# A change to a kernel

A Trainium2 kernel in Tile for eight cores. Each change is traced through the code before it is run; then its result is given, and at the end why.

## The inputs

From the reference program:

~~~python
kernel_name = 'mk_vit_tower_d1_tok_img2048_r4_a6f3b7'
~~~

The reference program's inputs, by name, type and shape, before any split over the cores:

~~~text
x: bfloat16 [16, 192, 64, 2]
L0_tok_log_dt: bfloat16 [192]
L0_tok_B_ri: bfloat16 [192, 64, 2]
L0_tok_inv_A_real: bfloat16 [192, 64]
L0_tok_A_imag: bfloat16 [192, 64]
L0_attn_weight_qkv: bfloat16 [3072, 512]
L0_attn_weight_proj: bfloat16 [512, 2048]
L0_ffn_router_weight: bfloat16 [64, 512]
L0_ffn_router_bias: bfloat16 [64]
L0_ffn_expert_bias: bfloat16 [64, 512]
~~~

## The kernel

This version passes the check below.

~~~python
import math
from contextlib import ExitStack
import ml_dtypes
import numpy as np
from concourse import mybir
from concourse.libnrt import PhysicalAddress
from concourse.replica_groups import get_dma_mask_from_physical, logical_to_physical_core_id
from concourse.kernels.custom_comms.mesh import tile_mesh_alltoall_device, tile_mesh_allgather_device
F32 = mybir.dt.float32
I32 = mybir.dt.int32
I16 = mybir.dt.int16
BF16 = mybir.dt.bfloat16
ACT = mybir.ActivationFunctionType
ALU = mybir.AluOpType
AX = mybir.AxisListType
NCORE = 8
B, H, N, L = 16, 192, 64, 512
HL = H // NCORE
CB = B // NCORE
TOK = CB * H
NA = L // 128
NH, NKV, D = 16, 4, 128
E_ = 64
GROUPS = [list(range(8))]
TWO_PI = 2.0 * math.pi
SIN_SCALE = TWO_PI * (1.0 - 1e-6) / 65536.0
NEG = -1.0e30
EPS = 1e-5
def input_shard_spec():
    ax = ("core_a", "core_b", "hbm")
    return {
        "x": (None, ax, None, None),
        "L0_tok_log_dt": (ax,),
        "L0_tok_B_ri": (ax, None, None),
        "L0_tok_inv_A_real": (ax, None),
        "L0_tok_A_imag": (ax, None),
        "L0_attn_weight_qkv": (ax, None),
        "L0_attn_weight_proj": (None, ax),
    }
NW = HL * 128
NG = 2 * HL * NA
B1, B0 = 8, 16
HM = 16
NM = HM * (B1 + B0)
ND = (HL - HM) * 128
KF, KR = 100, 56
MAGIC = 12582912.0
MAGIC_TURN = MAGIC * 65536.0
def _route(arm):
    rank = arm.logical % NCORE
    phys = [logical_to_physical_core_id(arm.logical - rank + r, arm.node_id_4) for r in range(NCORE)]
    masks = [get_dma_mask_from_physical(p, phys[0]) for p in phys]
    return rank, PhysicalAddress.from_phys(phys[0], node_id=arm.node_id_4), masks
def _tables():
    bf = ml_dtypes.bfloat16
    df = np.zeros((KF, NW + NG), np.float32)
    dr = np.zeros((KR, NM + NG + ND), np.float32)
    for h in range(HL):
        for piece in range(3):
            row = 32 * piece + h
            df[row, NG + h * 128 : NG + (h + 1) * 128] = np.arange(128) - 64
            for g in range(2):
                o = g * HL * NA + h * NA
                df[row, o : o + NA] = 128.0 * np.arange(NA) + 64
        for piece in range(2):
            row = 32 * piece + h
            if h < HM:
                dr[row, h * B1 : (h + 1) * B1] = B0 * np.arange(B1)
                o = HM * B1 + h * B0
                dr[row, o : o + B0] = np.arange(B0)
            else:
                o = NM + NG + (h - HM) * 128
                dr[row, o : o + 128] = np.arange(128)
            for g in range(2):
                o = g * HL * NA + h * NA
                dr[row, NM + o : NM + o + NA] = 128.0 * np.arange(NA)
    df[96, NG:] = 1.0
    df[97, : HL * NA] = 1.0
    df[98, HL * NA : NG] = 1.0
    df[99, NG:] = 1.0
    off = np.zeros((128, 128), np.float32)
    q = 16384.0
    off[96, 0::2] = q
    off[97, 0::2], off[97, 1::2] = q, -q
    off[98, :] = 2 * q
    off[99] = MAGIC
    swap = np.zeros((128, 128), np.float32)
    swap[np.arange(128), np.arange(128) ^ 1] = 1.0
    ident = np.eye(128, dtype=np.float32)
    i = np.arange(128)
    mask0 = np.where(i[None, :] <= i[:, None], 0.0, NEG)
    mask1 = np.where(np.arange(64)[None, :] <= (i % 64)[:, None], 0.0, NEG)
    consts = np.concatenate([ident, off, swap, mask0, mask1], axis=1)
    return df.astype(bf), dr.astype(bf), consts.astype(bf)
def kernel(tc, ins, outs):
    nc = tc.nc
    out = outs[0]
    df_np, dr_np, consts_np = _tables()
    df_d = nc.inline_tensor(df_np)
    dr_d = nc.inline_tensor(dr_np)
    consts_d = nc.inline_tensor(consts_np)
    x, log_dt, B_ri = ins["x"], ins["L0_tok_log_dt"], ins["L0_tok_B_ri"]
    invA, A_im = ins["L0_tok_inv_A_real"], ins["L0_tok_A_imag"]
    wqkv, wproj = ins["L0_attn_weight_qkv"], ins["L0_attn_weight_proj"]
    wr, rb, eb = ins["L0_ffn_router_weight"], ins["L0_ffn_router_bias"], ins["L0_ffn_expert_bias"]
    V, G, A, T = nc.vector, nc.gpsimd, nc.scalar, nc.tensor
    with ExitStack() as st:
        const = st.enter_context(tc.tile_pool(name="const", bufs=1))
        big = st.enter_context(tc.tile_pool(name="big", bufs=1))
        psum = st.enter_context(tc.psum_pool(name="psum", bufs=1))
        ssm_cm = tc.tile_pool(name="ssm", bufs=1)
        ssm = ssm_cm.__enter__()
        def ps(shape, dt, tag, name):
            return psum.tile(shape, dt, tag=tag, bufs={"q": 2, "s": 4, "t": 1, "o": 1}[tag], name=name)
        aim_b = ssm.tile([HL, N], BF16, name="aim_b")
        inv_b = ssm.tile([HL, N], BF16, name="inv_b")
        ldt_b = ssm.tile([HL, 1], BF16, name="ldt_b")
        bri = ssm.tile([HL, N, 2], BF16, name="bri")
        cst = const.tile([128, 576], BF16, name="cst")
        df = ssm.tile([KF, NW + NG], BF16, name="df")
        dr = ssm.tile([KR, NM + NG + ND], BF16, name="dr")
        xin = ssm.tile([128, 3, N * 2], BF16, name="xin")
        wq_nat = ssm.tile([128, 3, 512], BF16, name="wq_nat")
        wp_nat = const.tile([128, 4, 256], BF16, name="wp_nat")
        wr_nat = const.tile([E_, 512], BF16, name="wr_nat")
        rb_t = const.tile([1, E_], BF16, name="rb_t")
        eb_t = const.tile([E_, 512], BF16, name="eb_t")
        nc.sync.dma_start(out=inv_b[:], in_=invA[:, :])
        A.dma_start(out=ldt_b[:], in_=log_dt[:].unsqueeze(1))
        nc.sync.dma_start(out=aim_b[:], in_=A_im[:, :])
        A.dma_start(out=cst[:, 0:256], in_=consts_d[:, 0:256])
        nc.sync.dma_start(out=wr_nat[:], in_=wr[:, :])
        nc.sync.dma_start(out=wq_nat[:], in_=wqkv[:, :].rearrange("(j p) f -> p j f", p=128))
        nc.sync.dma_start(out=dr[:], in_=dr_d[:, :])
        A.dma_start(out=bri[:], in_=B_ri[:, :, :])
        nc.sync.dma_start(out=df[:, 0:1216], in_=df_d[:, 0:1216])
        nc.sync.dma_start(
            out=xin[:],
            in_=x[:, :, :, :].rearrange("c h n r -> (c h) (n r)").rearrange("(j p) f -> p j f", p=128),
        )
        nc.sync.dma_start(out=df[:, 1216:], in_=df_d[:, 1216:])
        nc.sync.dma_start(out=cst[:, 256:], in_=consts_d[:, 256:])
        nc.sync.dma_start(out=wp_nat[:], in_=wproj[:, :].rearrange("(m p) e -> p m e", p=128))
        nc.sync.dma_start(out=rb_t[:], in_=rb[:].unsqueeze(0))
        nc.sync.dma_start(out=eb_t[:], in_=eb[:, :])
        ident = cst[:, 0:128]
        swap = cst[:, 256:384]
        mask0 = cst[:, 384:512]
        mask1 = cst[:, 512:576]
        epst = const.tile([128, 1], F32, name="epst")
        G.memset(epst[:], EPS)
        lr = ssm.tile([KR, 128], BF16, name="lr")
        G.memset(lr[:], 0.0)
        onesd = const.tile([128, 128], BF16, name="onesd")
        G.memset(onesd[:], 1.0 / L)
        ones = const.tile([1, 128], BF16, name="ones")
        G.memset(ones[:], 1.0)
        order = tc.manual_schedule(
            engines={mybir.EngineType.PE, mybir.EngineType.DVE, mybir.EngineType.Activation, mybir.EngineType.Pool}
        )
        order.__enter__()
        warm = ssm.tile([1, 1], F32, name="warm")
        A.activation(warm[:], epst[0:1], ACT.Exp)
        P2 = [HL, N, 2]
        def flat(t):
            return t.rearrange("h n r -> h (n r)")
        def two(ap):
            return ap.unsqueeze(2).broadcast_to(P2)
        dt = ssm.tile([HL, 1], F32, name="dt")
        A.activation(dt[:], ldt_b[:], ACT.Exp)
        eA = ssm.tile(P2, F32, name="eA")
        A.activation(eA[:], two(inv_b[:]), ACT.Exp)
        wrm = const.tile([E_, 1], F32, name="wrm")
        wrc = const.tile([E_, 512], BF16, name="wrc")
        A.activation(wrc[:], wr_nat[:], ACT.Copy, scale=-1.0 / L, accum_out=wrm[:])
        A.activation(wrc[:], wr_nat[:], ACT.Identity, bias=wrm[:])
        wsq = ssm.tile([128, 3], F32, name="wsq")
        wq_c = ssm.tile([128, 3, 512], BF16, name="wq_c")
        A.activation(wq_c[:, 0], wq_nat[:, 0], ACT.Copy, scale=1.0 / L, accum_out=wsq[:, 0:1])
        par = ssm.tile([HL, 5, N, 2], BF16, name="par")
        V.tensor_copy(par[:, 0], ldt_b[:].unsqueeze(2).broadcast_to(P2))
        V.tensor_copy(par[:, 1], two(inv_b[:]))
        V.tensor_copy(par[:, 2, :, 0], aim_b[:])
        V.tensor_scalar(par[:, 2, :, 1], aim_b[:], -1.0, None, op0=ALU.mult)
        lf = ssm.tile([128, 128], BF16, name="lf")
        V.tensor_copy(lf[:], cst[:, 128:256])
        f, fr, re = (ssm.tile(P2, F32, name=n) for n in ("f", "fr", "re"))
        V.tensor_scalar(re[:], eA[:], dt[:], -1.0, op0=ALU.mult, op1=ALU.mult)
        V.tensor_scalar(f[:], two(aim_b[:]), dt[:], 65536.0 / TWO_PI, op0=ALU.mult, op1=ALU.mult)
        rrem = ssm.tile(P2, F32, name="rrem")
        G.tensor_copy(lr[0:HL], flat(re[:]))
        G.tensor_tensor(flat(rrem[:]), flat(re[:]), lr[0:HL], op=ALU.subtract)
        G.tensor_copy(lr[32 : 32 + HL], flat(rrem[:]))
        G.tensor_copy(par[:, 3], two(bri[:, :, 0]))
        G.tensor_copy(par[:, 4, :, 0], bri[:, :, 1])
        G.tensor_scalar(par[:, 4, :, 1], bri[:, :, 1], -1.0, 1.0, op0=ALU.mult, op1=ALU.mult)
        V.tensor_scalar(fr[:], f[:], MAGIC_TURN, MAGIC_TURN, op0=ALU.add, op1=ALU.subtract)
        V.tensor_tensor(fr[:], f[:], fr[:], op=ALU.subtract)
        rem = fr
        for piece in range(3):
            view = lf[32 * piece : 32 * piece + HL, :]
            V.tensor_copy(view, flat(rem[:]))
            if piece < 2:
                nxt = ssm.tile(P2, F32, name=f"rem{piece}")
                V.tensor_tensor(flat(nxt[:]), flat(rem[:]), view, op=ALU.subtract)
                rem = nxt
        prT = ps([128, 5, HL], BF16, "o", "prT")
        for j in range(5):
            T.transpose(prT[:, j], flat(par[:, j]), ident[:HL, :HL])
        wrT = const.tile([128, NA, E_], BF16, name="wrT")
        tp = ps([128, NA, E_], BF16, "t", "tp3")
        for a in range(NA):
            T.transpose(tp[:, a, :], wrc[:, a * 128 : (a + 1) * 128], ident[:E_, :E_])
        def small(name, k=1, dtp=F32):
            return ssm.tile([128, k, HL] if k > 1 else [128, HL], dtp, name=name)
        dtT, eAT, pT = small("dtT"), small("eAT"), small("pT", 3)
        A.activation(dtT[:], prT[:, 0], ACT.Exp)
        A.activation(eAT[:], prT[:, 1], ACT.Exp)
        V.tensor_copy(pT[:], prT[:, 2:5])
        aimT, bT = pT[:, 0], pT[:, 1:3]
        yi = small("yi", 2, I32)
        reT = small("reT")
        V.tensor_tensor(reT[:], eAT[:], dtT[:], op=ALU.mult)
        V.scalar_tensor_tensor(yi[:, 0], aimT, 65536.0 / TWO_PI, dtT[:], op0=ALU.mult, op1=ALU.mult)
        V.scalar_tensor_tensor(yi[:, 1], aimT, 32768.0 / TWO_PI, dtT[:], op0=ALU.mult, op1=ALU.mult)
        th = small("th")
        A.activation(th[:], reT[:], ACT.Tanh, scale=-0.5)
        den, a2 = small("den"), small("a2")
        G.tensor_tensor(den[:], eAT[:], eAT[:], op=ALU.mult)
        G.tensor_tensor(a2[:], aimT, aimT, op=ALU.mult)
        G.tensor_tensor(den[:], den[:], a2[:], op=ALU.add)
        V.tensor_copy(wrT[:], tp[:])
        mm = ssm.tile([128, NM], F32, name="mm")
        gmag = ssm.tile([128, NG], F32, name="gmag")
        mag = ssm.tile([128, HL, B1, B0], BF16, name="mag")
        magf = mag[:].rearrange("p h b c -> p (h b c)")
        for o, n, dst in (
            (0, NM, mm[:]),
            (NM, NG, gmag[:]),
            (NM + NG, 512, magf[:, HM * 128 : HM * 128 + 512]),
            (NM + NG + 512, 512, magf[:, HM * 128 + 512 :]),
        ):
            pr = ps([128, 512], F32, "q", "pr")
            T.matmul(pr[:, :n], lr[:], dr[:, o : o + n], start=True, stop=True)
            A.activation(dst, pr[:, :n], ACT.Exp)
        m1 = mm[:, 0 : HM * B1].rearrange("p (h b) -> p h b", h=HM)
        m0 = mm[:, HM * B1 :].rearrange("p (h b) -> p h b", h=HM)
        for i in range(4):
            hs = slice(4 * i, 4 * i + 4)
            G.tensor_tensor(
                mag[:, hs],
                m1[:, hs].unsqueeze(3).broadcast_to([128, 4, B1, B0]),
                m0[:, hs].unsqueeze(2).broadcast_to([128, 4, B1, B0]),
                op=ALU.mult,
            )
        def low16(ap):
            return ap.bitcast(I16)[..., ::2]
        sn = ssm.tile([128, NW], BF16, name="sn")
        wst = ssm.tile([128, NW], BF16, name="wst")
        def phase(o, n):
            pf = ps([128, 512], F32, "s", "pf")
            T.matmul(pf[:, :n], lf[0:KF, :], df[:, o : o + n], start=True, stop=True)
            return pf
        pfs = {}
        def sine(i):
            pf = pfs.pop(i)
            A.activation(sn[:, i * 512 : (i + 1) * 512], low16(pf[:]), ACT.Sin, scale=SIN_SCALE)
        def weight(eng, i):
            s = slice(i * 512, (i + 1) * 512)
            eng.tensor_tensor(wst[:, s], magf[:, s], sn[:, s], op=ALU.mult)
        V.tensor_reduce(wsq[:, 1:3], wq_nat[:, 1:3], axis=AX.X, op=ALU.add)
        V.tensor_scalar(wsq[:, 1:3], wsq[:, 1:3], 1.0 / L, None, op0=ALU.mult)
        for j in range(3):
            V.tensor_scalar(wq_c[:, j], wq_nat[:, j], wsq[:, j : j + 1], None, op0=ALU.subtract)
        pfg = phase(0, NG)
        ti = ssm.tile([128, NG], I32, name="ti")
        V.tensor_copy(ti[:], pfg[:, :NG])
        A.preload_act_table(ACT.Sin)
        syh = small("syh", 2)
        A.activation(
            syh[:].rearrange("p k h -> p (k h)"),
            low16(yi[:].rearrange("p k h -> p (k h)")),
            ACT.Sin,
            scale=SIN_SCALE,
        )
        gsin = ssm.tile([128, NG], F32, name="gsin")
        A.activation(gsin[:], low16(ti[:]), ACT.Sin, scale=SIN_SCALE)
        pfs[0] = phase(NG, 512)
        sine(0)
        wq_mine = ssm.tile([128, NA, 384], BF16, name="wq_mine")
        for half in range(2):
            tp = ps([128, 2, 512], BF16, "to"[half], "tp")
            for k in range(2):
                for j in range(3):
                    a = half * 2 + k
                    T.transpose(tp[:, k, j * 128 : (j + 1) * 128], wq_c[:, j, a * 128 : (a + 1) * 128], ident)
            (A.copy if half else V.tensor_copy)(wq_mine[:, half * 2 : half * 2 + 2], tp[:, :, 0:384])
        wqT = big.tile([128, NCORE, NA, 384], BF16, name="wqT")
        rx = big.tile([128, NCORE, CB, NA, HL], BF16, name="rx")
        rr = big.tile([128, CB, NCORE, HL], BF16, name="rr")
        wpT = big.tile([128, NCORE, 2, 576], BF16, name="wpT")
        xch = tc.collective(replica_groups=GROUPS, shared_outs=[wqT[:], rx[:], rr[:], wpT[:]], sems=4)
        cc = xch.__enter__()
        def send(i, dst, src, **pattern):
            return i, cc.remote_dma_broadcast_einops(dst, src, remote_sem=cc.sems[i], **pattern)
        def receive(i, inc, dst):
            cc.wait_inc(cc.sems[i], inc, acquire=[dst])
        got_wq = send(
            0, wqT[:].rearrange("p r a e -> p r (a e)"), wq_mine[:].rearrange("p a e -> p (a e)"), repeat="R p f -> S p R f"
        )
        for i in (1, 2):
            pfs[i] = phase(NG + i * 512, 512)
        cT = [ssm.tile([128, B, HL], BF16, name=f"cs{r}") for r in range(2)]
        ct = ps([128, 3, 128], BF16, "o", "ct")
        for j in range(3):
            T.transpose(ct[:, j, :], xin[:, j], ident)
        pfs[3] = phase(NG + 3 * 512, 512)
        sine(1)
        A.copy(cT[0][:].rearrange("p c h -> p (c h)"), ct[:].rearrange("p j q -> p (j q)"))
        weight(G, 0)
        weight(G, 1)
        ct1 = ps([128, B, HL], F32, "t", "ct1")
        T.matmul(ct1[:], swap, cT[0][:], start=True, stop=True)
        for i in (4, 5):
            pfs[i] = phase(NG + i * 512, 512)
        sine(2)
        sine(3)
        A.copy(cT[1][:], ct1[:])
        sine(4)
        sine(5)
        A.preload_act_table_set("natural_log_exp_and_others")
        p, s2, t0 = small("p"), small("s2"), small("t0")
        sy, sh = syh[:, 0], syh[:, 1]
        V.tensor_scalar(p[:], th[:], 1.0, None, op0=ALU.add)
        V.scalar_tensor_tensor(den[:], th[:], 1.0, den[:], op0=ALU.subtract, op1=ALU.mult)
        V.reciprocal(den[:], den[:])
        def b2(ap):
            return ap.unsqueeze(1).broadcast_to([128, 2, HL])
        e1 = small("e1", 2)
        ma, mb, pp, bb, qq = small("ma", 2), small("mb", 2), small("pp", 2), small("bb", 2), small("qq", 2)
        V.scalar_tensor_tensor(bb[:], bT, 2.0, b2(den[:]), op0=ALU.mult, op1=ALU.mult)
        V.scalar_tensor_tensor(s2[:], sh, 2.0, sh, op0=ALU.mult, op1=ALU.mult)
        V.tensor_tensor(e1[:, 1], p[:], sy, op=ALU.mult)
        V.tensor_tensor(t0[:], s2[:], p[:], op=ALU.mult)
        gs = ssm.tile([128, 2, HL, NA], F32, name="gs")
        V.tensor_tensor(gs[:].rearrange("p g h a -> p (g h a)"), gmag[:], gsin[:], op=ALU.mult)
        V.scalar_tensor_tensor(e1[:, 0], th[:], 2.0, t0[:], op0=ALU.mult, op1=ALU.subtract)
        V.tensor_tensor(ma[:], e1[:], b2(eAT[:]), op=ALU.mult)
        V.tensor_tensor(mb[:], e1[:], b2(aimT), op=ALU.mult)
        V.tensor_tensor(pp[:, 0], ma[:, 0], mb[:, 1], op=ALU.subtract)
        V.tensor_tensor(pp[:, 1], mb[:, 0], ma[:, 1], op=ALU.add)
        V.tensor_tensor(ma[:], pp[:], b2(bb[:, 0]), op=ALU.mult)
        V.tensor_tensor(mb[:], pp[:], b2(bb[:, 1]), op=ALU.mult)
        V.tensor_tensor(qq[:, 0], ma[:, 0], mb[:, 1], op=ALU.subtract)
        V.tensor_tensor(qq[:, 1], mb[:, 0], ma[:, 1], op=ALU.add)
        xr = ssm.tile([128, 2, HL, NA], F32, name="xr")
        xi = ssm.tile([128, 2, HL, NA], F32, name="xi")
        g12 = ssm.tile([128, 2, HL, NA], F32, name="g12")
        for dst, k in ((xr, 0), (xi, 1)):
            V.tensor_tensor(
                dst[:],
                gs[:],
                qq[:, k].unsqueeze(1).unsqueeze(3).broadcast_to([128, 2, HL, NA]),
                op=ALU.mult,
            )
        V.tensor_tensor(g12[:, 0], xr[:, 0], xi[:, 1], op=ALU.add)
        V.tensor_tensor(g12[:, 1], xr[:, 1], xi[:, 0], op=ALU.subtract)
        u = ssm.tile([128, 2, HL, NA, B], BF16, name="u")
        def outer(eng, hg, r):
            hs = slice(hg * 8, hg * 8 + 8)
            cv = cT[r][:, :, hs].rearrange("p c h -> p h c").unsqueeze(2).broadcast_to([128, 8, NA, B])
            gv = g12[:, r, hs].unsqueeze(3).broadcast_to([128, 8, NA, B])
            eng.tensor_tensor(u[:, r, hs], cv, gv, op=ALU.mult)
        snd_h = big.tile([128, B, NA, HL], BF16, name="snd_h")
        snd_r = big.tile([128, B, HL], BF16, name="snd_r")
        sq = ssm.tile([128, 3, B, NA, 8], BF16, name="sq")
        def ssm_heads(hg):
            kp = ps([128, 8, NA, B], F32, "s", "kp")
            for h8 in range(8):
                h = hg * 8 + h8
                for r in range(2):
                    T.matmul(
                        kp[:, h8].rearrange("p a c -> p (a c)"),
                        wst[:, h * 128 : (h + 1) * 128],
                        u[:, r, h].rearrange("p a c -> p (a c)"),
                        start=r == 0,
                        stop=r == 1,
                    )
            hv = snd_h[:, :, :, hg * 8 : hg * 8 + 8]
            A.copy(hv.rearrange("p c a h -> p a c h"), kp[:].rearrange("p h a c -> p a c h"))
            return hv
        def norm_sums(hg, src, k, stt, o):
            for a in range(NA):
                T.matmul(
                    stt[:, k, :, o : o + 8], onesd[:], src[:, :, a],
                    start=a == 0, stop=a == NA - 1, skip_group_check=True,
                )
        def norm_scale(stt, hs):
            n = hs.stop - hs.start
            m2, var = (ssm.tile([128, B, n], F32, name=f"{k}{n}") for k in ("m2", "var"))
            A.activation(m2[:], stt[:, 0], ACT.Square)
            V.tensor_tensor(var[:], stt[:, 1], m2[:], op=ALU.subtract)
            A.activation(var[:], var[:], ACT.Ln, bias=epst[:])
            A.activation(snd_r[:, :, hs], var[:], ACT.Exp, scale=-0.5)
        outer(V, 0, 0)
        outer(G, 0, 1)
        outer(G, 2, 0)
        weight(G, 5)
        weight(V, 2)
        outer(V, 1, 0)
        outer(V, 1, 1)
        weight(V, 3)
        h0 = ssm_heads(0)
        weight(V, 4)
        outer(V, 2, 1)
        h1 = ssm_heads(1)
        sttA = ps([128, 2, B, 16], F32, "q", "sttA")
        sttB = ps([128, 2, B, 8], F32, "o", "sttB")
        norm_sums(0, h0, 0, sttA, 0)
        h2 = ssm_heads(2)
        for hg, hv in enumerate((h0, h1, h2)):
            V.tensor_tensor(sq[:, hg], hv, hv, op=ALU.mult)
        norm_sums(0, sq[:, 0], 1, sttA, 0)
        norm_sums(1, h1, 0, sttA, 8)
        norm_sums(1, sq[:, 1], 1, sttA, 8)
        norm_sums(2, h2, 0, sttB, 0)
        norm_sums(2, sq[:, 2], 1, sttB, 0)
        got_x = send(
            1, rx[:].rearrange("p s c a h -> p s (c a h)"), snd_h[:].rearrange("p (s c) a h -> p s (c a h)", c=CB),
            rearrange="R P S F -> S P R F",
        )
        pb, p1s = [[], []], []
        for i in range(2):
            for c in range(CB):
                t = const.tile([128, 4, 64], BF16, name=f"pb{c}{i}")
                G.memset(t[:], 0.0)
                pb[c].append(t)
        for g in range(NKV):
            t = const.tile([128, 2, CB, 192], BF16, name=f"p1_{g}")
            G.memset(t[:, :, 1, 0:64], 0.0)
            p1s.append(t)
        receive(*got_wq, wqT[:])
        norm_scale(sttA, slice(0, 16))
        norm_scale(sttB, slice(16, 24))
        got_r = send(2, rr[:], snd_r[:], rearrange="R p (S c) h -> S p c R h")
        receive(*got_x, rx[:])
        receive(*got_r, rr[:])
        wp_mine = big.tile([128, 2, 576], BF16, name="wp_mine")
        tp = ps([128, 2, 512], BF16, "t", "tp2")
        for k in range(2):
            for m in range(4):
                T.transpose(tp[:, k, m * 128 : (m + 1) * 128], wp_nat[:, m, k * 128 : (k + 1) * 128], ident)
        V.tensor_copy(wp_mine[:, :, 0:512], tp[:])
        rp = ps([128, 2, E_], F32, "s", "rp")
        for k in range(2):
            for m in range(4):
                T.matmul(rp[:, k], wp_nat[:, m, k * 128 : (k + 1) * 128], wrT[:, m], start=m == 0, stop=m == 3)
        A.copy(wp_mine[:, :, 512:576], rp[:])
        rbp = ps([128, E_], F32, "s", "rbp")
        T.matmul(rbp[:], ones[:], rb_t[:], start=True, stop=True)
        rbb = const.tile([128, E_], F32, name="rbb")
        A.copy(rbb[:], rbp[:])
        ssm_cm.__exit__(None, None, None)
        sb = st.enter_context(tc.tile_pool(name="sb", bufs=2, reuse_waits="tile"))
        xT = big.tile([128, NA, TOK], BF16, name="xT")
        rk = rr[:].rearrange("p c r h -> p c (r h)")
        rlo, rhi = rk[:, :, 0:128], rk[:, :, 128:192]
        rq = const.tile([128, 3], F32, name="rq")
        rhc = const.tile([1, CB, 64], BF16, name="rhc")
        def by_token(dst, src):
            for o, n, c, r, h in ((0, 192, 0, 0, 0), (256, 120, 1, 0, 0), (376, 8, 1, 5, 0), (192, 16, 1, 5, 8), (208, 48, 1, 6, 0)):
                if n < HL:
                    G.tensor_copy(dst[:, :, o : o + n], src[:, r, c, :, h : h + n])
                else:
                    G.tensor_copy(
                        dst[:, :, o : o + n].rearrange("p a (r h) -> p a r h", h=HL),
                        src[:, r : r + n // HL, c].rearrange("p r a h -> p a r h"),
                    )
        scale = 1.0 / math.sqrt(D)
        oT = big.tile([128, NH, TOK], BF16, name="oT")
        vs = []
        def project_v():
            for t in range(3):
                vp = ps([128, NKV, D], F32, "q", "vp")
                for a in range(NA):
                    T.matmul(vp[:], xT[:, a, t * 128 : (t + 1) * 128], wqT[:, 1::2, a, 256:384], start=a == 0, stop=a == NA - 1)
                vt = const.tile([128, NKV, D], BF16, name=f"v{t}")
                A.mul(vt[:], vp[:], rq[:, t : t + 1])
                vs.append(vt)
        qkv = []
        for g in range(NKV):
            q0 = const.tile([128, 4, CB, 128], BF16, name=f"q0_{g}")
            q1 = const.tile([128, CB, 4, 64], BF16, name=f"q1_{g}")
            kt = const.tile([128, TOK], BF16, name=f"kt_{g}")
            qkv.append((q0, q1, kt))
        def project(g, i):
            q0, q1, kt = qkv[g]
            blk = g * 6 + i
            pp = ps([128, TOK], F32, "q", "qkp")
            for a in range(NA):
                T.matmul(
                    pp[:].rearrange("p (c r h) -> p c r h", c=CB, r=NCORE),
                    wqT[:, blk // 3, a, (blk % 3) * 128 : (blk % 3 + 1) * 128],
                    rx[:, :, :, a].rearrange("p r c h -> p c r h"),
                    start=a == 0,
                    stop=a == NA - 1,
                )
            v = pp[:].rearrange("p (c s) -> p c s", c=CB)
            lo, hi = v[:, :, 0:128], v[:, :, 128:192]
            if i == 4:
                V.scalar_tensor_tensor(
                    kt[:].rearrange("p (k s) -> p k s", k=3)[:, 0:3:2], lo, scale, rlo, op0=ALU.mult, op1=ALU.mult
                )
                V.scalar_tensor_tensor(
                    kt[:, 128:256].rearrange("p (c s) -> p c s", c=CB), hi, scale, rhi, op0=ALU.mult, op1=ALU.mult
                )
            elif g == 0 and i < 3:
                eng = V.tensor_copy if i % 2 else A.copy
                eng(q0[:, i], lo)
                eng(q1[:, :, i], hi)
            elif i % 2:
                V.tensor_tensor(q0[:, i], lo, rlo, op=ALU.mult)
                V.tensor_tensor(q1[:, :, i], hi, rhi, op=ALU.mult)
            else:
                A.copy(q0[:, i], lo)
                A.copy(q1[:, :, i], hi)
                G.tensor_tensor(q0[:, i], q0[:, i], rlo, op=ALU.mult)
                G.tensor_tensor(q1[:, :, i], q1[:, :, i], rhi, op=ALU.mult)
        class Soft:
            def __init__(self, g, c):
                self.g, self.c = g, c
                self.nm = sb.tile([128, 6], F32, tag="nm", bufs=4, name="nm")
                self.ss = sb.tile([128, 6], F32, tag="ss", bufs=4, name="ss")
                self.rs = sb.tile([128, 6], F32, tag="rs6", bufs=4, name="rs6")
                self.p0 = sb.tile([128, 4, 128], BF16, tag="p0", bufs=4, name="p0")
            def scores0(self):
                q0, _, kt = qkv[self.g]
                ko = self.c * 192 + (0 if self.c == 0 else 64)
                s0 = self.s0 = ps([128, 4, 128], F32, "s", "s0")
                T.matmul(s0[:], ident, mask0.unsqueeze(1).broadcast_to([128, 4, 128]), start=True, stop=False)
                for i in range(4):
                    T.matmul(s0[:, i], q0[:, i, self.c], kt[:, ko : ko + 128], start=False, stop=i == 3)
                V.tensor_reduce(self.nm[:, 0:4], s0[:], axis=AX.X, op=ALU.max, negate=True)
            def scores1(self):
                _, q1, kt = qkv[self.g]
                c = self.c
                mo = 128 if c == 0 else 0
                s1_ = self.s1 = ps([128, 2, 192], F32, "s", "s1_")
                T.matmul(
                    s1_[:, :, mo : mo + 64], ident, mask1.unsqueeze(1).broadcast_to([128, 2, 64]),
                    start=True, stop=False, skip_group_check=True,
                )
                for i in range(2):
                    T.matmul(
                        s1_[:, i], q1[:, c, 2 * i : 2 * i + 2].rearrange("p i s -> p (i s)"), kt[:, c * 192 : c * 192 + 192],
                        start=False, stop=i == 1, skip_group_check=True,
                    )
                V.tensor_reduce(self.nm[:, 4:6], s1_[:], axis=AX.X, op=ALU.max, negate=True)
            def exps0(self):
                for i in range(4):
                    A.activation(
                        self.p0[:, i], self.s0[:, i], ACT.Exp, bias=self.nm[:, i : i + 1], accum_out=self.ss[:, i : i + 1]
                    )
            def exps1(self):
                for i in range(2):
                    A.activation(
                        p1s[self.g][:, i, self.c], self.s1[:, i], ACT.Exp,
                        bias=self.nm[:, 4 + i : 5 + i], accum_out=self.ss[:, 4 + i : 5 + i],
                    )
            def scale0(self):
                p0, rs = self.p0, self.rs
                V.reciprocal(rs[:, 0:4], self.ss[:, 0:4])
                for i in range(4):
                    if i < 3:
                        V.tensor_scalar(p0[:, i], p0[:, i], rs[:, i : i + 1], None, op0=ALU.mult)
                    else:
                        G.tensor_scalar(p0[:, i], p0[:, i], rs[:, i : i + 1], 1.0, op0=ALU.mult, op1=ALU.mult)
            def scale1(self):
                p1, rs, c = p1s[self.g], self.rs, self.c
                V.reciprocal(rs[:, 4:6], self.ss[:, 4:6])
                V.tensor_scalar(p1[:, 0, c], p1[:, 0, c], rs[:, 4:5], None, op0=ALU.mult)
                G.tensor_scalar(p1[:, 1, c], p1[:, 1, c], rs[:, 5:6], 1.0, op0=ALU.mult, op1=ALU.mult)
        def transposed(sm, between=lambda: None):
            g, c = sm.g, sm.c
            p0, p1f = sm.p0, p1s[g][:].rearrange("p i c t -> p i (c t)")
            pt = ps([128, 1024], BF16, "t", "pt")
            for i in range(4):
                T.transpose(pt[:, i * 128 : (i + 1) * 128], p0[:, i], ident)
            ko = 0 if c == 0 else 256
            for i in range(2):
                T.transpose(pt[:, 512 + i * 128 : 640 + i * 128], p1f[:, i, ko : ko + 128], ident)
            for i in range(2):
                T.transpose(pt[:, 768 + i * 128 : 896 + i * 128], p1f[:, i, 128:256], ident)
            pts = sb.tile([128, 768], BF16, tag="pts", bufs=3, name="pts")
            V.tensor_copy(pts[:], pt[:, 0:768])
            between()
            rows = slice(64 * c, 64 * c + 64)
            A.copy(pb[c][g % 2][rows], pt[rows, 768:1024].rearrange("p (i s) -> p i s", i=4))
            return pts
        def values(g, c, pts):
            og = oT[:, 4 * g : 4 * g + 4]
            op = ps([128, 4, 128], F32, "o", "op")
            T.matmul(op[:].rearrange("p i s -> p (i s)"), vs[2 * c][:, g], pts[:, 0:512], start=True, stop=True)
            A.copy(og[:, :, 256 * c : 256 * c + 128], op[:])
            op1 = ps([128, 4, 64], F32, "t", "op1")
            T.matmul(op1[:], vs[1][:, g], pb[c][g % 2][:], start=True, stop=False)
            T.matmul(op1[:], vs[2 * c][:, g], pts[:, 512:768].rearrange("p (i s) -> p i s", i=4), start=False, stop=True)
            V.tensor_copy(og[:, :, 128 + 64 * c : 192 + 64 * c], op1[:])
        every_all = wqT[:].rearrange("p r a e -> p (r a e)").rearrange("p (t r l) -> p t r l", t=3, r=NCORE)
        to0 = tc.collective(replica_groups=GROUPS, shared_outs=[wqT[:]], sems=3)
        lgs, accs = {}, {}
        def proj(t, heads, first=False):
            ts = slice(t * 128, (t + 1) * 128)
            if first:
                lgs[t] = ps([128, E_], F32, "s" if t == 1 else "q", "lg")
                if t < 2:
                    accs[t] = [(ps([128, 512], F32, "s" if t else "q", "acc"), 0, 512)]
                else:
                    accs[t] = [(ps([128, 256], F32, "s", f"acc{o}"), o, 256) for o in (0, 256)]
                for a in range(NA):
                    T.matmul(lgs[t][:], xT[:, a, ts], wrT[:, a], start=a == 0, stop=False, skip_group_check=True)
                    for acc, o, n in accs[t]:
                        if o <= a * 128 < o + n:
                            T.matmul(acc[:, a * 128 - o : (a + 1) * 128 - o], xT[:, a, ts], ident, start=a * 128 == o, stop=False)
            def logits(k):
                T.matmul(
                    lgs[t][:], oT[:, k, ts], wpT[:, k // 2, k % 2, 512:576], start=False, stop=k == NH - 1, skip_group_check=True
                )
            def rows(k, part):
                acc, o, n = part
                T.matmul(acc[:], oT[:, k, ts], wpT[:, k // 2, k % 2, o : o + n], start=False, stop=k == NH - 1)
            if len(accs[t]) == 1:
                for k in heads:
                    rows(k, accs[t][0])
                    logits(k)
            else:
                for part in accs[t]:
                    for k in heads:
                        rows(k, part)
                    if part is accs[t][0]:
                        for k in heads:
                            logits(k)
        def ffn(t):
            parts, lg = accs[t], lgs[t]
            w = lambda shape, name, dtp=F32: sb.tile(shape, dtp, tag=name, name=name)
            st6, mv, rs = w([128, 2, 6], "st6"), w([128, 2], "mv"), w([128, 1], "rs")
            for i, (acc, o, n) in enumerate(parts):
                V.bn_stats(st6[:, i], acc[:])
            V.bn_aggr(mv[:], st6[:, 0 : len(parts)])
            A.activation(rs[:], mv[:, 1:2], ACT.Ln, bias=epst[:])
            A.activation(rs[:], rs[:], ACT.Exp, scale=-0.5)
            yield
            lo, t8 = w([128, E_], "lo"), w([128, 8], "t8")
            V.scalar_tensor_tensor(lo[:], lg[:], rs[:], rbb[:], op0=ALU.mult, op1=ALU.add)
            V.max(t8[:], lo[:])
            nmx, e, z, e8, sk = w([128, 1], "nmx"), w([128, E_], "e"), w([128, 1], "z"), w([128, 8], "e8"), w([128, 1], "sk")
            V.tensor_scalar(nmx[:], t8[:, 0:1], -1.0, None, op0=ALU.mult)
            A.activation(e[:], lo[:], ACT.Exp, bias=nmx[:], accum_out=z[:])
            A.activation(e8[:], t8[:], ACT.Exp, bias=nmx[:], accum_out=sk[:])
            mr = w([128, E_], "mr")
            V.match_replace(mr[:], t8[:], lo[:], -3.0e38)
            yield
            rz, rsS, al, be = (w([128, 1], n) for n in ("rz", "rsS", "al", "be"))
            wf = w([128, E_], "wf", BF16)
            V.scalar_tensor_tensor(wf[:], mr[:], -2.9e38, e[:], op0=ALU.is_lt, op1=ALU.mult)
            V.reciprocal(rz[:], z[:])
            V.scalar_tensor_tensor(rsS[:], sk[:], rz[:], rs[:], op0=ALU.mult, op1=ALU.mult)
            yield
            wp_ = ps([E_, 128], BF16, "t", "wp_")
            T.transpose(wp_[:], wf[:], ident)
            wT = w([E_, 128], "wT", BF16)
            V.tensor_copy(wT[:], wp_[:])
            pe = ps([128, 512], F32, "o", "pe")
            T.matmul(pe[:], wT[:], eb_t[:], start=True, stop=True)
            V.tensor_scalar(al[:], rsS[:], 1.0, None, op0=ALU.add)
            V.scalar_tensor_tensor(be[:], rsS[:], -1.0, mv[:, 0:1], op0=ALU.mult, op1=ALU.mult)
            base = w([128, 512], "base")
            for acc, o, n in parts:
                A.activation(base[:, o : o + n], acc[:], ACT.Identity, scale=al[:], bias=be[:])
            yield
            mine = sb.tile([128, 512], BF16, tag="mine", bufs=3, name="mine")
            V.scalar_tensor_tensor(mine[:], pe[:], rz[:], base[:], op0=ALU.mult, op1=ALU.add)
            every = every_all[:, t]
            for arm in tc.SwitchCoreId([mybir.EngineType.Pool]):
                rank, pa, masks = _route(arm)
                if rank == 0:
                    if t == 0:
                        link.wait_entry_barrier(synchronizes=[wqT[:]])
                    link.wait_inc(link.sems[t], sum(m.bit_count() for m in masks[1:]), acquire=[every])
                else:
                    link.remote_dma(
                        every[:, rank], mine[:], remote_sem=link.sems[t],
                        pid=pa.pnc, routing_id=pa.rid, dma_engine_mask=masks[rank],
                    )
            ov = out[:, :, :].rearrange("(r c) h l -> c h r l", c=CB)
            for src, rs_ in ((mine[:].unsqueeze(1), slice(0, 1)), (every[:, 1:], slice(1, NCORE))):
                if t == 0:
                    nc.sync.dma_start(out=ov[0, 0:128, rs_], in_=src)
                elif t == 2:
                    nc.sync.dma_start(out=ov[1, 0:128, rs_], in_=src)
                else:
                    nc.sync.dma_start(out=ov[0, 128:192, rs_], in_=src[0:64])
                    nc.sync.dma_start(out=ov[1, 128:192, rs_], in_=src[64:128])
        def drain(gen):
            for _ in gen:
                pass
        for i in (0, 1, 2, 3, 4):
            project(0, i)
        q0, q1, _ = qkv[0]
        V.tensor_tensor(q0[:, 0:3], q0[:, 0:3], rlo.unsqueeze(1).broadcast_to([128, 3, CB, 128]), op=ALU.mult)
        V.tensor_tensor(q1[:, :, 0:3], q1[:, :, 0:3], rhi.unsqueeze(2).broadcast_to([128, CB, 3, 64]), op=ALU.mult)
        by_token(xT, rx)
        got_wp = send(
            3, wpT[:].rearrange("p r k e -> p r (k e)"), wp_mine[:].rearrange("p k e -> p (k e)"), repeat="R p f -> S p R f"
        )
        receive(*got_wp, wpT[:])
        xch.__exit__(None, None, None)
        A.copy(rhc[:], rhi[0:1])
        rqp = ps([128, 3], F32, "o", "rqp")
        for i, m in enumerate((rlo[0:1, 0], rhc[:].rearrange("p c s -> p (c s)"), rlo[0:1, 1])):
            T.matmul(rqp[:, i : i + 1], m, ones[0:1, 0:1], start=True, stop=True)
        A.copy(rq[:], rqp[:])
        def heads(t, a, b):
            return lambda: proj(t, range(a, b), first=a == 0)
        fill = [(lambda g=g, i=i: project(g, i)) for g in range(1, NKV) for i in (4, 0, 1, 2, 3)]
        fill += [heads(t, a, a + 3) for t in range(2) for a in (0, 3, 6, 9)]
        counts = [(3, 1), (1, 1), (2, 1), (1, 1), (2, 1), (1, 1), (1, 1), (2, 1)]
        def take(n):
            for _ in range(n):
                fill.pop(0)()
        units = [(g, c) for g in range(NKV) for c in range(CB)]
        sms = [Soft(*units[n]) for n in range(2)]
        sms[0].scores0()
        sms[0].scores1()
        sms[0].exps0()
        sms[0].exps1()
        take(2)
        sms[1].scores0()
        sms[1].scores1()
        for n, (g, c) in enumerate(units):
            last = n == len(units) - 1
            sm = sms[n]
            sm.scale0()
            sm.scale1()
            if n == 0:
                take(counts[n][0])
                project_v()
            if not last:
                sms[n + 1].exps0()
            if n:
                take(counts[n][0])
            if last:
                proj(0, range(12, 16))
                f0, f1, f2 = ffn(0), ffn(1), ffn(2)
            pts = transposed(sm)
            if not last:
                sms[n + 1].exps1()
            if n + 2 < len(units):
                sms.append(Soft(*units[n + 2]))
                sms[-1].scores0()
                sms[-1].scores1()
            if last:
                link = to0.__enter__()
                next(f0)
            take(counts[n][1])
            values(g, c, pts)
        next(f0)
        proj(1, range(12, 16))
        proj(2, range(0, 4), first=True)
        next(f0)
        next(f0)
        proj(2, range(4, 8))
        next(f1)
        next(f1)
        drain(f0)
        proj(2, range(8, 12))
        next(f1)
        proj(2, range(12, 16))
        next(f1)
        next(f2)
        drain(f1)
        drain(f2)
        to0.__exit__(None, None, None)
        order.__exit__(None, None, None)
~~~

## The check

Each version is built for the chip and then run in the instruction-level simulator with its race detector on. The run must end, and the outputs must be finite and agree with the reference within bounds. A version can fail by a data race, a semaphore race, a deadlock, NaN or inf, wrong values, a read of memory that it has not written, or a refusal by the build. The simulator fills memory that was never written with NaN and refuses most reads of bytes that still belong to an earlier tile. Tile gives a tile its slot at its first write; tiles of one tag take their slots in the order in which the code first writes them, while other ready work may be reordered; a deadlock over slots is found when the kernel is built.

## Change 1, to the kernel above

~~~diff
--- before.py
+++ after.py
@@ -204,7 +204,32 @@
                 nxt = ssm.tile(P2, F32, name=f"rem{piece}")
                 V.tensor_tensor(flat(nxt[:]), flat(rem[:]), view, op=ALU.subtract)
                 rem = nxt
-        prT = ps([128, 5, HL], BF16, "o", "prT")
+        wqT = big.tile([128, 3, NCORE, NA, 128], BF16, name="wqT")
+        rx = big.tile([128, NCORE, CB, NA, HL], BF16, name="rx")
+        rr = big.tile([128, CB, NCORE, HL], BF16, name="rr")
+        wpT = big.tile([128, NCORE, 2, 576], BF16, name="wpT")
+        xch = tc.collective(replica_groups=GROUPS, shared_outs=[wqT[:], rx[:], rr[:], wpT[:]], sems=6)
+        cc = xch.__enter__()
+        def send(i, dst, src, **pattern):
+            return i, cc.remote_dma_broadcast_einops(dst, src, remote_sem=cc.sems[i], **pattern)
+        def receive(i, inc, dst):
+            cc.wait_inc(cc.sems[i], inc, acquire=[dst])
+        wq_mine = ssm.tile([128, 3, NA, 128], BF16, name="wq_mine")
+        tps, got_wq = {}, []
+        def wq_turn(j):
+            tps[j] = ps([128, NA, 128], BF16, "oto"[j], "tp")
+            for a in range(NA):
+                T.transpose(tps[j][:, a], wq_c[:, j, a * 128 : (a + 1) * 128], ident)
+        def wq_send(j):
+            got_wq.append(
+                send(
+                    3 + j, wqT[:, j].rearrange("p r a e -> p r (a e)"), wq_mine[:, j].rearrange("p a e -> p (a e)"),
+                    repeat="R p f -> S p R f",
+                )
+            )
+        def centre(j):
+            V.tensor_scalar(wq_c[:, j], wq_nat[:, j], wsq[:, j : j + 1], None, op0=ALU.subtract)
+        prT = ps([128, 5, HL], BF16, "s", "prT")
         for j in range(5):
             T.transpose(prT[:, j], flat(par[:, j]), ident[:HL, :HL])
         wrT = const.tile([128, NA, E_], BF16, name="wrT")
@@ -213,6 +238,8 @@
             T.transpose(tp[:, a, :], wrc[:, a * 128 : (a + 1) * 128], ident[:E_, :E_])
         def small(name, k=1, dtp=F32):
             return ssm.tile([128, k, HL] if k > 1 else [128, HL], dtp, name=name)
+        centre(0)
+        wq_turn(0)
         dtT, eAT, pT = small("dtT"), small("eAT"), small("pT", 3)
         A.activation(dtT[:], prT[:, 0], ACT.Exp)
         A.activation(eAT[:], prT[:, 1], ACT.Exp)
@@ -229,6 +256,7 @@
         G.tensor_tensor(den[:], eAT[:], eAT[:], op=ALU.mult)
         G.tensor_tensor(a2[:], aimT, aimT, op=ALU.mult)
         G.tensor_tensor(den[:], den[:], a2[:], op=ALU.add)
+        V.tensor_copy(wq_mine[:, 0], tps[0][:])
         V.tensor_copy(wrT[:], tp[:])
         mm = ssm.tile([128, NM], F32, name="mm")
         gmag = ssm.tile([128, NG], F32, name="gmag")
@@ -245,7 +273,7 @@
             A.activation(dst, pr[:, :n], ACT.Exp)
         m1 = mm[:, 0 : HM * B1].rearrange("p (h b) -> p h b", h=HM)
         m0 = mm[:, HM * B1 :].rearrange("p (h b) -> p h b", h=HM)
-        for i in range(4):
+        def mag_outer(i):
             hs = slice(4 * i, 4 * i + 4)
             G.tensor_tensor(
                 mag[:, hs],
@@ -253,6 +281,10 @@
                 m0[:, hs].unsqueeze(2).broadcast_to([128, 4, B1, B0]),
                 op=ALU.mult,
             )
+        mag_outer(0)
+        wq_send(0)
+        mag_outer(1)
+        mag_outer(2)
         def low16(ap):
             return ap.bitcast(I16)[..., ::2]
         sn = ssm.tile([128, NW], BF16, name="sn")
@@ -270,9 +302,10 @@
             eng.tensor_tensor(wst[:, s], magf[:, s], sn[:, s], op=ALU.mult)
         V.tensor_reduce(wsq[:, 1:3], wq_nat[:, 1:3], axis=AX.X, op=ALU.add)
         V.tensor_scalar(wsq[:, 1:3], wsq[:, 1:3], 1.0 / L, None, op0=ALU.mult)
-        for j in range(3):
-            V.tensor_scalar(wq_c[:, j], wq_nat[:, j], wsq[:, j : j + 1], None, op0=ALU.subtract)
+        centre(1)
+        centre(2)
         pfg = phase(0, NG)
+        wq_turn(1)
         ti = ssm.tile([128, NG], I32, name="ti")
         V.tensor_copy(ti[:], pfg[:, :NG])
         A.preload_act_table(ACT.Sin)
@@ -286,32 +319,17 @@
         gsin = ssm.tile([128, NG], F32, name="gsin")
         A.activation(gsin[:], low16(ti[:]), ACT.Sin, scale=SIN_SCALE)
         pfs[0] = phase(NG, 512)
+        wq_turn(2)
+        V.tensor_copy(wq_mine[:, 1], tps[1][:])
+        wq_send(1)
+        mag_outer(3)
         sine(0)
-        wq_mine = ssm.tile([128, NA, 384], BF16, name="wq_mine")
-        for half in range(2):
-            tp = ps([128, 2, 512], BF16, "to"[half], "tp")
-            for k in range(2):
-                for j in range(3):
-                    a = half * 2 + k
-                    T.transpose(tp[:, k, j * 128 : (j + 1) * 128], wq_c[:, j, a * 128 : (a + 1) * 128], ident)
-            (A.copy if half else V.tensor_copy)(wq_mine[:, half * 2 : half * 2 + 2], tp[:, :, 0:384])
-        wqT = big.tile([128, NCORE, NA, 384], BF16, name="wqT")
-        rx = big.tile([128, NCORE, CB, NA, HL], BF16, name="rx")
-        rr = big.tile([128, CB, NCORE, HL], BF16, name="rr")
-        wpT = big.tile([128, NCORE, 2, 576], BF16, name="wpT")
-        xch = tc.collective(replica_groups=GROUPS, shared_outs=[wqT[:], rx[:], rr[:], wpT[:]], sems=4)
-        cc = xch.__enter__()
-        def send(i, dst, src, **pattern):
-            return i, cc.remote_dma_broadcast_einops(dst, src, remote_sem=cc.sems[i], **pattern)
-        def receive(i, inc, dst):
-            cc.wait_inc(cc.sems[i], inc, acquire=[dst])
-        got_wq = send(
-            0, wqT[:].rearrange("p r a e -> p r (a e)"), wq_mine[:].rearrange("p a e -> p (a e)"), repeat="R p f -> S p R f"
-        )
+        A.copy(wq_mine[:, 2], tps[2][:])
+        wq_send(2)
         for i in (1, 2):
             pfs[i] = phase(NG + i * 512, 512)
         cT = [ssm.tile([128, B, HL], BF16, name=f"cs{r}") for r in range(2)]
-        ct = ps([128, 3, 128], BF16, "o", "ct")
+        ct = ps([128, 3, 128], BF16, "t", "ct")
         for j in range(3):
             T.transpose(ct[:, j, :], xin[:, j], ident)
         pfs[3] = phase(NG + 3 * 512, 512)
@@ -319,7 +337,7 @@
         A.copy(cT[0][:].rearrange("p c h -> p (c h)"), ct[:].rearrange("p j q -> p (j q)"))
         weight(G, 0)
         weight(G, 1)
-        ct1 = ps([128, B, HL], F32, "t", "ct1")
+        ct1 = ps([128, B, HL], F32, "o", "ct1")
         T.matmul(ct1[:], swap, cT[0][:], start=True, stop=True)
         for i in (4, 5):
             pfs[i] = phase(NG + i * 512, 512)
@@ -395,13 +413,13 @@
                     stt[:, k, :, o : o + 8], onesd[:], src[:, :, a],
                     start=a == 0, stop=a == NA - 1, skip_group_check=True,
                 )
-        def norm_scale(stt, hs):
-            n = hs.stop - hs.start
-            m2, var = (ssm.tile([128, B, n], F32, name=f"{k}{n}") for k in ("m2", "var"))
-            A.activation(m2[:], stt[:, 0], ACT.Square)
-            V.tensor_tensor(var[:], stt[:, 1], m2[:], op=ALU.subtract)
+        def norm_scale():
+            m2, var = (ssm.tile([128, B, HL], F32, name=k) for k in ("m2", "var"))
+            for stt, hs in ((sttA, slice(0, 16)), (sttB, slice(16, 24))):
+                A.activation(m2[:, :, hs], stt[:, 0], ACT.Square)
+                V.tensor_tensor(var[:, :, hs], stt[:, 1], m2[:, :, hs], op=ALU.subtract)
             A.activation(var[:], var[:], ACT.Ln, bias=epst[:])
-            A.activation(snd_r[:, :, hs], var[:], ACT.Exp, scale=-0.5)
+            A.activation(snd_r[:], var[:], ACT.Exp, scale=-0.5)
         outer(V, 0, 0)
         outer(G, 0, 1)
         outer(G, 2, 0)
@@ -439,9 +457,9 @@
             t = const.tile([128, 2, CB, 192], BF16, name=f"p1_{g}")
             G.memset(t[:, :, 1, 0:64], 0.0)
             p1s.append(t)
-        receive(*got_wq, wqT[:])
-        norm_scale(sttA, slice(0, 16))
-        norm_scale(sttB, slice(16, 24))
+        for j in range(3):
+            receive(*got_wq[j], wqT[:, j])
+        norm_scale()
         got_r = send(2, rr[:], snd_r[:], rearrange="R p (S c) h -> S p c R h")
         receive(*got_x, rx[:])
         receive(*got_r, rr[:])
@@ -483,7 +501,7 @@
             for t in range(3):
                 vp = ps([128, NKV, D], F32, "q", "vp")
                 for a in range(NA):
-                    T.matmul(vp[:], xT[:, a, t * 128 : (t + 1) * 128], wqT[:, 1::2, a, 256:384], start=a == 0, stop=a == NA - 1)
+                    T.matmul(vp[:], xT[:, a, t * 128 : (t + 1) * 128], wqT[:, 2, 1::2, a], start=a == 0, stop=a == NA - 1)
                 vt = const.tile([128, NKV, D], BF16, name=f"v{t}")
                 A.mul(vt[:], vp[:], rq[:, t : t + 1])
                 vs.append(vt)
@@ -500,7 +518,7 @@
             for a in range(NA):
                 T.matmul(
                     pp[:].rearrange("p (c r h) -> p c r h", c=CB, r=NCORE),
-                    wqT[:, blk // 3, a, (blk % 3) * 128 : (blk % 3 + 1) * 128],
+                    wqT[:, blk % 3, blk // 3, a],
                     rx[:, :, :, a].rearrange("p r c h -> p c r h"),
                     start=a == 0,
                     stop=a == NA - 1,
@@ -606,7 +624,7 @@
             T.matmul(op1[:], vs[1][:, g], pb[c][g % 2][:], start=True, stop=False)
             T.matmul(op1[:], vs[2 * c][:, g], pts[:, 512:768].rearrange("p (i s) -> p i s", i=4), start=False, stop=True)
             V.tensor_copy(og[:, :, 128 + 64 * c : 192 + 64 * c], op1[:])
-        every_all = wqT[:].rearrange("p r a e -> p (r a e)").rearrange("p (t r l) -> p t r l", t=3, r=NCORE)
+        every_all = wqT[:].rearrange("p j r a e -> p (j r a e)").rearrange("p (t r l) -> p t r l", t=3, r=NCORE)
         to0 = tc.collective(replica_groups=GROUPS, shared_outs=[wqT[:]], sems=3)
         lgs, accs = {}, {}
         def proj(t, heads, first=False):
@@ -704,14 +722,16 @@
         def drain(gen):
             for _ in gen:
                 pass
-        for i in (0, 1, 2, 3, 4):
+        for i in (0, 1, 2):
             project(0, i)
         q0, q1, _ = qkv[0]
         V.tensor_tensor(q0[:, 0:3], q0[:, 0:3], rlo.unsqueeze(1).broadcast_to([128, 3, CB, 128]), op=ALU.mult)
         V.tensor_tensor(q1[:, :, 0:3], q1[:, :, 0:3], rhi.unsqueeze(2).broadcast_to([128, CB, 3, 64]), op=ALU.mult)
+        project(0, 3)
+        project(0, 4)
         by_token(xT, rx)
         got_wp = send(
-            3, wpT[:].rearrange("p r k e -> p r (k e)"), wp_mine[:].rearrange("p k e -> p (k e)"), repeat="R p f -> S p R f"
+            0, wpT[:].rearrange("p r k e -> p r (k e)"), wp_mine[:].rearrange("p k e -> p (k e)"), repeat="R p f -> S p R f"
         )
         receive(*got_wp, wpT[:])
         xch.__exit__(None, None, None)
~~~

### Trace

1. Hunks in diff order.
- `wqT`, `rx`, `rr`, `wpT`, `xch` and the helpers move up. `wqT` becomes `[128, 3, NCORE, NA, 128]`, sems go 4 to 6, `wq_mine` becomes `[128, 3, NA, 128]`. `prT` moves from tag "o" to "s".
- `centre(0)` and `wq_turn(0)` run before `dtT`; the copy into `wq_mine[:, 0]` comes before the `wrT` copy.
- The `mag` loop becomes `mag_outer(i)`, with `wq_send(0)` after the first.
- `centre(1)`, `centre(2)`, `wq_turn(1)`, `wq_turn(2)`, `wq_send(1)`, `mag_outer(3)`, `wq_send(2)` are spread around `sine(0)`.
- `ct` goes to tag "t", `ct1` to "o".
- `norm_scale` merges two calls; three receives replace one.
- `project_v`, `project` and `every_all` take the new layout.
- `project(0, 3)` and `project(0, 4)` follow the two V products; the `wp` send uses semaphore 0.

2. Names. `wq_turn` and `centre` need `wq_c`, `wsq`, `wq_nat`: all exist before the par block. `small` is defined before `dtT` as before. `wq_turn` stores into `tps[j]` and does not rebind `tp`, so `V.tensor_copy(wrT[:], tp[:])` still reads tp3. `m1`, `m0` precede the first `mag_outer`. No name is read unbound.

3. Is `wq_c[:, 0]` centred with the right mean? `A.activation(wq_c[:, 0], ..., scale=1.0 / L, accum_out=wsq[:, 0:1])` writes the mean early on ACT. `centre(0)` reads that column and overwrites the scratch; Tile orders the RAW and WAW. The later reduce and scaling touch only `wsq[:, 1:3]`, and `centre(1)`, `centre(2)` follow them. Each of the three columns is final at its read.

4. PSUM tag "o" (one slot): tps[0], tps[2], ct1, sttB, rqp, and so on. The reader of tps[0] is the V copy into `wq_mine[:, 0]`, which stands after the yi products and before the `wrT` copy. tps[2] is read by `A.copy(wq_mine[:, 2], ...)` after `sine(0)`; ct1 by `A.copy(cT[1][:], ct1[:])`.
Tag "t" (one slot): tp3, tps[1], ct, tp2. Readers: V `wrT` copy, V copy into `wq_mine[:, 1]`, ACT copy into cT[0].

5. Can PE, V and ACT wait in a ring under the manual order? PE: prT, tp3, tps[0], four pr, pfg, tps[1], pfs0, tps[2], pfs1, pfs2, ct, pfs3, ct1, pfs4, pfs5. tps[1] needs the `wrT` copy; V reaches it after the pT copy (prT, already done) and the tps[0] copy. Between that and the wq_mine[1] copy V runs the centring and the `ti` copy, which needs pfg, issued on PE before tps[1]. tps[2] needs only the tps[0] copy. ct needs the wq_mine[1] copy, whose source PE has finished by then. ct1 needs the ACT copy of tps[2], behind `sine(0)`, which needs pfs0, earlier on PE. No edge points forward.

6. Tag "s" (four slots): prT, pfg, pfs0, pfs1, then pfs2 in prT's slot, pfs3 in pfg's, pfs4 in pfs0's, pfs5 in pfs1's. prT is released by the two Exp activations and the pT copy, all long before. pfs4 needs `sine(0)`, pfs5 needs `sine(1)`; ACT reaches `sine(1)` after the wq_mine[2] copy, and pfs1 was written earlier. sine(2) and sine(3) need pfs2 and pfs3, issued before. Afterwards kp, rp, rbp follow as before. The ring is one longer at the head and still drains.

7. Does the Pool queue stall something that feeds its own sends? Pool: mag_outer(0), send 0, mag_outer(1), mag_outer(2), send 1, mag_outer(3), send 2, weight(G, 0), weight(G, 1). Send 0 waits the V copy of tps[0]; the V products before it need eAT and dtT, not Pool results of the mag group. The den and a2 operations precede on Pool. Send 1 waits V, which waits pfg from lf and df. Send 2 waits ACT after `sine(0)`. `magf` for heads 12 to 15 is written by mag_outer(3) before `weight(V, 3)`, a tracked cross-engine dependency; `weight(G, 0)` needs heads 0 to 3 only. Across cores, a send needs peers to have entered; `xch.__enter__()` stands ahead of any send on each core. No ring.

8. Semaphores. wq pieces use `3 + j`, so 3, 4, 5; x uses 1, r uses 2, wp uses 0. With `sems=6` the largest index 5 fits. Each has one send and one `wait_inc` with the count that its own send returned. The Trainium skill's DMA page warns that two transfers in flight on one semaphore can satisfy a wait early; here none is shared. Whether six sems cost anything elsewhere does not show; the NeuronCore has 256.

9. Shapes and layout of the sends. `wqT[:, j]` is [128, 8, 4, 128], viewed as p r (a e) with 512 elements; `wq_mine[:, j]` is [128, 4, 128], viewed as 512. Match. Partitions stay in dim 0. `project` formerly read core blk//3, columns (blk%3)*128; now j = blk%3, r = blk//3. For blk 0: (0, 0); blk 10: (1, 3); blk 22: (1, 7), the same rows. `project_v` used 256:384 of odd cores, now `wqT[:, 2, 1::2, a]`, [128, 4, 128]: 512 columns, one bank. V blocks 6g+5 give core 2g+1, j = 2. Values agree.

10. `every_all`: 3*8*4*128 = 12288 = 3*8*512. Remote writes into wqT are still entered after the same point. All `project` and `project_v` reads precede `to0.__enter__()` in program order. The region for t = 0 is now the j = 0 plane, but `shared_outs=[wqT[:]]` covers the whole tile.

11. Does an ssm buffer get reused under a send? `wq_mine` was in ssm before too, and is the same 3072 bytes per partition. The `sb` pool opens after `ssm_cm.__exit__` with per-tile waits, and Tile's releases depend on all accessors, the sends included. The sends are also earlier than before.

12. `norm_scale`: m2 and var total 2 * 1536 bytes, equal to the former 2 * (1024 + 512). sttA [128, 2, 16, 16] feeds m2 columns 0 to 16, sttB columns 16 to 24; Ln then reads all 24, each written. V takes one PSUM input (`stt[:, 1]`) and one SBUF input. `snd_r` is written whole before send 2. Legal.

13. Moved projections. `project(0, 3)` takes `elif i % 2`, writing q0[:, 3] alone; the V product covers 0:3, written by projects 0 to 2. kt comes from project 4 before `scores0`. With two "q" slots, project 2 reuses project 0's after ACT copies, project 3 reuses project 1's after V copies, project 4 reuses project 2's after ACT copies. V waits at the products for rr, already received. Nothing circular.

14. PSUM hardware rules: tps tiles are 1024 bytes, bf16 transposes in even aligned runs; the transposes overwrite and do not accumulate. Copies read them whole, ordered by Tile. ct1 as fp32 is 1536 bytes with start=True. GpSimd touches no PSUM.

15. Weighing: no fault follows from the printed lines. The riskiest new access is PE's write of tps[2] into the single "o" bank; it closes on `V.tensor_copy(wq_mine[:, 0], tps[0][:])`, earlier in V's order than anything depending on tps[2]. The remaining doubt lies in the collective's internals with an earlier entry and three partial acquires. The forecast is a pass.

Verdict before the run: it passes the check (chance of passing: 82 in 100).

### Result

The version passed the check.

## Why change 1 passed

A near version read memory that it had not written, or went out of bounds:

~~~text
concourse.bass_interp.WorkerFailure: Worker process crashed during simulation: 1 (exit code 1), 2 (exit code 1), 4 (exit code 1), 5 (exit code 1), 6 (exit code 1), 7 (exit code 1)
Worker 1 raised RuntimeError: Attempt to read data for sbuf tensor wq_mine_195 (id: 42) accessed memory that's uninitialized
(The other workers' errors are in this exception's `raised`, and on stderr.)
~~~

From that version to this one:

~~~diff
--- before.py
+++ after.py
@@ -274,9 +274,5 @@
         m1 = mm[:, 0 : HM * B1].rearrange("p (h b) -> p h b", h=HM)
         m0 = mm[:, HM * B1 :].rearrange("p (h b) -> p h b", h=HM)
-        for i in range(4):
-            if i == 1:
-                wq_send(0)
-            elif i == 3:
-                wq_send(1)
+        def mag_outer(i):
             hs = slice(4 * i, 4 * i + 4)
             G.tensor_tensor(
@@ -286,4 +282,8 @@
                 op=ALU.mult,
             )
+        mag_outer(0)
+        wq_send(0)
+        mag_outer(1)
+        mag_outer(2)
         def low16(ap):
             return ap.bitcast(I16)[..., ::2]
@@ -322,4 +322,6 @@
         wq_turn(2)
         V.tensor_copy(wq_mine[:, 1], tps[1][:])
+        wq_send(1)
+        mag_outer(3)
         sine(0)
         A.copy(wq_mine[:, 2], tps[2][:])
@@ -730,5 +732,5 @@
         by_token(xT, rx)
         got_wp = send(
-            3, wpT[:].rearrange("p r k e -> p r (k e)"), wp_mine[:].rearrange("p k e -> p (k e)"), repeat="R p f -> S p R f"
+            0, wpT[:].rearrange("p r k e -> p r (k e)"), wp_mine[:].rearrange("p k e -> p (k e)"), repeat="R p f -> S p R f"
         )
         receive(*got_wp, wpT[:])
~~~

The easiest place to break was the second push of `wq_mine`. `wq_send(1)` reads `wq_mine[:, 1]`, whose only writer is `V.tensor_copy(wq_mine[:, 1], tps[1][:])`. Tile derives a read-after-write wait from the accesses in the order the code writes them, so a send written ahead of its copy gets no wait on that copy.

This version writes that copy first, then `wq_send(1)`, then `mag_outer(3)`. The other pieces keep the same order: the copy into `wq_mine[:, 0]` stands before `mag_outer(0)` and `wq_send(0)`, and `A.copy(wq_mine[:, 2], tps[2][:])` stands directly before `wq_send(2)`.

In the near version the loop called `wq_send(1)` at `elif i == 3`, ahead of `wq_turn(1)` and of the copy. Its run stopped on "accessed memory that's uninitialized" for `wq_mine_195`. The message names no slice; it is `wq_mine[:, 1]` by elimination, because only the three sends read the tile, and in both versions piece 0 is copied before its send and piece 2 just before its own. Splitting the loop into `mag_outer(i)` lets the send stand after its copy and still ahead of the last mag product. The diff also moves the `wp` send from semaphore 3, which piece 0 uses, to semaphore 0; the reported read of unwritten source bytes does not turn on that line.

The rule comes from the code's order and Tile's dependency tracking; the message confirms it. The chip itself was not run.

The trace in hindsight. The forecast was right. Step 7 decided it with "Send 1 waits V", but it assumed that the copy is written before the send and never quoted that order.

Step 5, "tps[2] needs only the tps[0] copy": its transposes also read `wq_c[:, 2]`, written by `centre(2)`.

Step 11, "The sends are also earlier than before": piece 2 still follows `sine(0)`, an ACT copy and all four mag products.

Step 13, "writing q0[:, 3] alone": it also writes `q1[:, :, 3]`. "already received": `cc.wait_inc` by default executes nothing; the V products, now the first readers of `rr`, wait for the count.

Step 15 named `tps[2]` riskiest; the near failure was the send order. The pass settles its doubt about early entry and partial acquires in the simulator only.

To carry over. When a send is split into pieces and moved up among other work, check for each piece that the copy filling its source slice is written before the send, since Tile makes no wait for a writer that comes later in the code.
